# A change to a kernel

A Trainium2 kernel in raw Bass. Each change is traced through the code before it is run; then its result is given, and at the end why.

## The inputs

From the reference program:

~~~python
kernel_name = 'mk_lm_tower_d1_tok_ids1024_r4_5ae3b3'
~~~

The reference program's inputs, by name, type and shape:

~~~text
x: int32 [2, 2048]
L0_tok_U: float32 [25000, 64]
L0_tok_s: float32 [64]
L0_tok_Vt: float32 [64, 256]
L0_attn_keys: float32 [1, 1024, 256]
L0_attn_values: float32 [1, 1024, 256]
L0_attn_Wq_w: float32 [256, 256]
L0_attn_Wq_b: float32 [256]
L0_attn_Wk_w: float32 [256, 256]
L0_attn_Wk_b: float32 [256]
L0_attn_Wv_w: float32 [256, 256]
L0_attn_Wv_b: float32 [256]
L0_ffn_wg: float32 [256, 8]
L0_ffn_W: float32 [8, 256, 256]
L0_ffn_b: float32 [8, 256]
~~~

## The kernel

This version passes the check below. Parts that the changes do not touch are left out, as marked.

~~~python
# ... lines 1 to 5 stand in the diff
ACT = mybir.ActivationFunctionType
AX = mybir.AxisListType
F32 = mybir.dt.float32
BF16 = mybir.dt.bfloat16
I32 = mybir.dt.int32
P = 128
V, R = 25000, 64
H = 256
KC = H // P
B, S, T = 2, 2048, 1024
NH = 16
DH = H // NH
HG = 4
NG = NH // HG
SB = 512
NSB = S // SB
NBLK = B * NG * NSB
TT = T // P
J = 8
TG = P * J
NTG = B * S // TG
E = 8
CAP = B * S // E
EPS = 1e-5
SCALE = float(DH) ** -0.5
PIECES = (0, 0, 0, 1, 1, 2)
KPIECES = (0, 1, 2, 0, 1, 0)
KR = 16 * len(PIECES)
AHEAD = 13
# ... lines 35 to 40 stand in the diff
    def mark(self, ins):
        ins.then_inc(self.sem, 1)
        self.n += 1
        return self.n
    def link(self, ins):
        self.mark(ins)
        self.eng.wait_ge(self.sem, self.n)
def build(nc, x, U, s_rank, Vt, keys, values, Wq_w, Wq_b, Wk_w, Wk_b, Wv_w, Wv_b, wg, We, be, out):
    with ExitStack() as ctx:
        def sb(name, shape, dt=F32):
            return ctx.enter_context(nc.sbuf_tensor(name, shape, dt))
        def sem(name):
            return ctx.enter_context(nc.semaphore(name))
        q_dram = nc.dram_tensor("q_dram", (3, NBLK, HG * DH, SB), BF16).ap()
        k_dram = nc.dram_tensor("k_dram", (3, H, T), BF16).ap()
        a_dram = nc.dram_tensor("a_dram", (NBLK, P, SB), F32).ap()
        xd_dram = nc.dram_tensor("xd_dram", (E * CAP, PAY), F32).ap()
        rd_dram = nc.dram_tensor("rd_dram", (NBLK, HG, SB), F32).ap()
        res = sb("res", [P, NTG, J * H])
        kst = sb("kst", [P, NH * T], BF16)
        qst = sb("qst", [P, 4, HG, SB], BF16)
        vaug = sb("vaug", [P, NG, TT * HG * 32])
        vblk = sb("vblk", [P, TT, HG, 32])
        probs_area = sb("probs_area", [P, 2 * J * PAY])
        probs = probs_area[:, 0:4 * RING * SB].rearrange("p (r s) -> p r s", s=2 * SB)
        acc = sb("acc", [P, 2, SB])
# ... lines 67 to 73 left out
        mrow = sb("mrow", [P, 32], BF16)
        idx = sb("idx", [P, NTG * J], I32)
        srank = sb("srank", [R, 1])
        vt = sb("vt", [R, H])
        bq = sb("bq", [P, KC])
        bk = sb("bk", [P, KC])
        bv = sb("bv", [1, H])
        wgs = sb("wgs", [P, KC, E])
        early = sb("early", [P, 7680])
# ... lines 83 to 89 stand in the diff
        ri = sb("ri", [P, J], I32)
        rt = sb("rt", [P, J])
        rstd = sb("rstd", [P, 2, J])
        eidi = sb("eidi", [P, E], I32)
        eid = sb("eid", [P, E])
        rank8 = sb("rank8", [P, E])
        tidi = sb("tidi", [P, J], I32)
        tid = sb("tid", [P, J])
        lg = sb("lg", [P, J, E])
# ... lines 99 to 110 left out
        sidx = sb("sidx", [P, NTG, J], I32)
        pay_area = sb("pay_area", [P, 2 * J * PAY])
        oidx = sb("oidx", [P, 4, HG], I32)
        empty = sb("empty", [P, 4, HG])
        nmr = sb("nmr", [P, 2, J])
        def view(k):
            return probs[:, 2 * k:2 * k + 2, :].rearrange("p a b -> p (a b)")
        y_v = view(0).rearrange("p (j h) -> p j h", j=J)
        yT_v = view(1).rearrange("p (k t) -> p k t", k=KC)
        q32_v = view(2).rearrange("p (k t) -> p k t", k=KC)
        r_v = view(3).rearrange("p (k t) -> p k t", k=KC)
        kst32 = kst[:, :].bitcast(F32)
        flat = probs[:, :, :].rearrange("p a b -> p (a b)")
        pay = [a[:, n * J * PAY:(n + 1) * J * PAY].rearrange("p (j h) -> p j h", j=J)
               for a in (pay_area, probs_area) for n in range(2)]
        x_load = [p[:, 0:HG] for p in pay]
# ... lines 127 to 132 stand in the diff
        rdb = [early[:, 4608:6656], vaug[:, 0:2].rearrange("p a b -> p (a b)")]
        y2T = [a.rearrange("p (k t) -> p k t", k=KC) for a in
               [rdb[0]] + 3 * [vaug[:, 2:4].rearrange("p a b -> p (a b)")]]
        xe_T = [vaug[:, 2 + n].rearrange("p (c t) -> p c t", c=KC) for n in range(2)]
        we_load = kst32[:, 0:4096].rearrange("p (e c h) -> p e c h", e=E, c=KC)
        we_T = kst32[:, 4096:8192].rearrange("p (e n) -> p e n", e=E)
        flat = res[:, :, :].rearrange("p g n -> p (g n)")
        y_out = flat[:, 0:4096].rearrange("p (e n h) -> p e n h", e=4, n=HG)
        y_sum = flat[:, 4096:6144].rearrange("p (e n h) -> p e n h", e=2, n=HG)
        bb = flat[:, 6144:7168].rearrange("p (e h) -> p e h", e=4)
        we_now = flat[:, 7168:8192].rearrange("p (e n) -> p e n", e=2)
        ps = ctx.enter_context(nc.psum_tensor("ps", [P, 8, 512], F32))
        MAX_BANK, PV_BANK = 3, 7
        EXP_BANK = (0, 1, 2, 1)
        EXP_BACK = (4, 2, 4, 2)
# ... lines 148 to 154 stand in the diff
            lg_shifted ex_ready cnt_ready pre_ready sidx_ready scattered x_loaded0 x_loaded1 x_loaded2 x_loaded3
            xT_ready xT_kept e_ready0 e_ready1 y_free0 y_free1 e_chain y_chain y_out_ready we_kept
            out_stored0 out_stored1 out_stored2 out_stored3 base_stored den_loaded we_loaded rden_ready rden_stored
            h2_ready num_scaled weT_ready weT_kept rstd_ready zset p_chain ohs sp_go pool_go pe_go dve_go""".split()
        sm = {n: sem(n) for n in names}
        def stand(eng, name):
            eng.sem_inc(sm[name], 1)
        block = ctx.enter_context(nc.Block())
        @block.sync
        def _(sp):
            sp.dma_start(idx[:, :].rearrange("p (b h j) -> p b h j", b=B, j=J),
                         x.rearrange("b (h p j) -> p b h j", p=P, j=J)).then_inc(sm["idx_loaded"], 16)
            for n, w in ((1, Wk_w), (0, Wq_w), (2, Wv_w)):
                sp.dma_start(wload[:, n], w.rearrange("(c p) h -> p c h", p=P)).then_inc(sm["w_loaded"], 16)
                if n == 1:
                    sp.dma_start(keys_in, keys.rearrange("o (n p) h -> p (o n) h", p=P)).then_inc(sm["keys_loaded"], 16)
            sp.dma_start(bq[:, :], Wq_b.rearrange("(c p) -> p c", p=P), allow_slow_non_contiguous=True).then_inc(sm["c_loaded"], 16)
            sp.dma_start(bk[:, :], Wk_b.rearrange("(c p) -> p c", p=P), allow_slow_non_contiguous=True).then_inc(sm["c_loaded"], 16)
            sp.dma_start(bv[:, :], Wv_b.rearrange("(o h) -> o h", o=1)).then_inc(sm["c_loaded"], 16)
            sp.dma_start(srank[:, :], s_rank.rearrange("(r o) -> r o", o=1), allow_slow_non_contiguous=True).then_inc(sm["c_loaded"], 16)
            sp.dma_start(vt[:, :], Vt).then_inc(sm["c_loaded"], 16)
            sp.dma_start(wgs[:, :, :], wg.rearrange("(c p) e -> p c e", p=P)).then_inc(sm["c_loaded"], 16)
# ... lines 177 to 183 stand in the diff
                             k_dram[pc].rearrange("(h i) t -> i h t", i=DH)).then_inc(sm["k_stacked"], 16)
            def store_q(g):
                sp.wait_ge(sm["q_split"], g + 2)
                for r in range(3):
                    for c in range(KC):
# ... lines 189 to 195 stand in the diff
                    sp.dma_start(qst[16 * r:16 * r + 16, ds(i % 4, 1)].rearrange("p o j s -> p (o j) s"),
                                 q_dram[pc, ds(i, 1)].rearrange("o (j i) s -> (o i) j s", i=DH)
                                 ).then_inc(sm["q_loaded"], 16)
            def load_v(i, half):
                n = HALF_V
                sp.dma_start(vblk[:, 4 * half:4 * half + 4].rearrange("p t j c -> p (t j c)"),
                             vaug[:, ds((i // NSB) % NG, 1), half * n:(half + 1) * n].rearrange("p o n -> p (o n)")
                             ).then_inc(sm["vb_loaded" if half else "va_loaded"], 16)
            def load_m(i):
                sp.wait_ge(sm["mrow_ready"], i + 1)
                for c in range(2):
                    row = qst[KR + c:KR + c + 1, ds(i % 4, 1)].rearrange("p o j (t q s) -> p (o j t) q s", q=4, s=32)
                    for q in range(4):
                        sp.dma_start(row[:, :, q, :], mrow[32 * q + 16 * c:32 * q + 16 * c + 16, :]
                                     ).then_inc(sm["m_loaded"], 16)
            HALF_V = 4 * HG * 32
            store_q(0)
            store_q(1)
            sp.wait_ge(sm["q_pieces_stored"], 2 * 12 * 16)
            for i in range(3):
                load_q(i)
                if i < 2:
# ... lines 218 to 224 stand in the diff
            load_m(0)
            def store_acc(i):
                sp.wait_ge(sm["acc_ready"], i + 1)
                sp.dma_start(a_dram[ds(i, 1)].rearrange("o p s -> (o p) s"),
                             acc[:, ds(i % 2, 1)].rearrange("p o s -> p (o s)")).then_inc(sm["acc_stored"], 16)
            def block_sp(i, first=False, more_q=True, more=True, mid=None, end=None):
                sp.wait_ge(sm["pv_done"], TT * i)
                load_v(i, 1)
                if not first:
                    store_acc(i - 1)
                if more_q:
                    sp.wait_ge(sm["scores_ready"], HG * TT * i)
                    sp.wait_ge(sm["q_loaded"], 96 * (i + 3))
                    load_q(i + 3)
                if more:
                    load_m(i + 1)
                    if mid:
                        mid()
                    sp.wait_ge(sm["pv_done"], TT * i + 4)
                    load_v(i + 1, 0)
                if end:
                    end()
            block_sp(0, first=True)
# ... lines 248 to 257 stand in the diff
                sp.wait_ge(sm["rden_ready"], b + 1)
                sp.dma_start(rd_dram[n * b:n * (b + 1)].rearrange("n j s -> (n j) s"), rden[64 * b:64 * b + 64]
                             ).then_inc(sm["rden_stored"], 16)
            def load_att(g):
                for q in range(2):
                    for j in range(HG):
                        p0 = 64 * q + DH * j
                        n0 = 8 * g + 4 * q
                        sp.dma_start(num[g % 2][p0:p0 + DH].rearrange("p (n s) -> p n s", n=4),
                                     a_dram[n0:n0 + 4, 32 * j:32 * j + DH].rearrange("n x s -> x n s")
# ... lines 268 to 270 left out
                for q in range(2):
                    for j in range(HG):
                        p0 = 64 * q + DH * j
                        n0 = 8 * g + 4 * q
                        sp.dma_start(rdb[g % 2][p0:p0 + DH].rearrange("p (n s) -> p n s", n=4),
                                     rd_dram[n0:n0 + 4, j].unsqueeze(0).broadcast_to([DH, 4, SB])
                                     ).then_inc(sm[f"att_loaded{g}"], 16)
            def store_base(g):
                sp.wait_ge(sm["h2_ready"], g + 1)
                sp.dma_start(out[g * TG:(g + 1) * TG].rearrange("(p j) h -> p j h", p=P), pay[g][:, :, H:2 * H]
                             ).then_inc(sm["base_stored"], 16)
            def att0():
                store_rden(0)
                load_att(0)
            def att1():
# ... lines 286 to 300 stand in the diff
            sp.wait_ge(sm["lg_ready"], 1)
            load_att(2)
            sp.dma_start(we_load, We.rearrange("e (c p) h -> p e c h", p=P)).then_inc(sm["we_loaded"], 16)
            load_att(3)
            store_base(2)
            store_base(3)
            sp.wait_ge(sm["scattered"], NTG * J * 16)
            def load_expert(e, par):
                sp.dma_start(x_load[par], xd_dram[ds(e * CAP, CAP)].rearrange("(n p) h -> p n h", p=P)
                             ).then_inc(sm[f"x_loaded{par}"], 16)
                sp.dma_start(bb[:, par], be[ds(e, 1)].broadcast_to([P, H])).then_inc(sm[f"x_loaded{par}"], 16)
            sp.wait_ge(sm["base_stored"], NTG * 16)
# ... lines 313 to 318 left out
        def _(pool):
# ... lines 320 to 325 left out
                                       base=0, pattern=[[1, P]], channel_multiplier=-1))
            ch.link(pool.iota(eidi[:, :], [[1, E]], 0, 0))
            ch.link(pool.iota(tidi[:, :], [[1, J]], 1, J))
            ch.link(pool.tensor_copy(identb[:, :], ident[:, :]))
            ch.link(pool.tensor_copy(eid[:, :], eidi[:, :]))
            ch.link(pool.tensor_copy(tid[:, :], tidi[:, :]))
            pool.tensor_scalar(rank8[:, :], eid[:, :], -1.0, float(E), ALU.mult, ALU.add).then_inc(sm["const_made"], 1)
            pool.wait_ge(sm["idx_loaded"], 16)
            for g in range(NTG):
# ... lines 335 to 340 stand in the diff
                pool.dma_start(xd_dram[n * CAP:(n + 1) * CAP, :].rearrange("(p j) h -> p (j h)", p=P), zeros
                               ).then_inc(sm["zeroed"], 16)
            pool.wait_ge(sm["zeroed"], 16 * E)
            for g in range(2):
                pool.wait_ge(sm[f"att_loaded{g}"], 16 * 16)
                pool.tensor_tensor(num[g], num[g], rdb[g], ALU.mult).then_inc(sm["num_scaled"], 1)
                pool.wait_ge(sm["num_scaled"], g + 1)
                pool.tensor_tensor(pay[g][:, :, H:2 * H], res[:, g].rearrange("p (j h) -> p j h", j=J),
                                   num[g].rearrange("p (j h) -> p j h", j=J), ALU.add).then_inc(sm["h2_ready"], 1)
            pool.wait_ge(sm["zeroed"], 16 * E)
            for g in range(NTG):
# ... lines 352 to 356 left out
            pool.wait_ge(sm["base_stored"], 16 * NTG)
            with pool.Fori(0, E // 4) as u:
                for par in range(4):
                    pool.wait_ge(sm["y_out_ready"], 4 * u + par + 1)
                    stand(pool, "pool_go")
                    for n in range(4):
                        pool.indirect_dma_start(
                            out, bass.IndirectOffsetOnAxis(ap=oidx[:, par, n:n + 1], axis=0), y_out[:, par, n], None,
                            bounds_check=B * S - 1, oob_is_err=False).then_inc(sm[f"out_stored{par}"], 16)
# ... lines 366 to 368 left out
        def _(pe):
            pe.wait_ge(sm["w_loaded"], 48)
            pe.wait_ge(sm["const_made"], 1)
            for n, w in enumerate((1, 0, 2)):
                for k in range(KC):
                    for c in range(KC):
                        mm = pe.transpose(ps[:, n, (k * KC + c) * P:(k * KC + c + 1) * P],
                                          wload[:, w, c, k * P:(k + 1) * P], ident[:, :])
                mm.then_inc(sm["wT_ready"], 1)
            def turn_rows(st, src):
                for m in range(4):
                    k, q = m // 2, m % 2
                    if m >= 2:
                        pe.wait_ge(sm["turned_kept"], 4 * st + m - 1)
                    elif st:
                        pe.wait_ge(sm["projected_kept"], 4 * (st - 1) + m + 3)
                    for n in range(4):
                        mm = pe.transpose(ps[:, 6 + m % 2, n * P:(n + 1) * P], src[:, 4 * q + n, k * P:(k + 1) * P], ident[:, :])
                    mm.then_inc(sm["turned"], 1)
            def project(st, w):
                pe.wait_ge(sm["turned_kept"], 4 * st + 4)
                for m in range(4):
                    if m >= 2:
                        pe.wait_ge(sm["projected_kept"], 4 * st + m - 1)
                    if w == 2:
                        for u in range(2):
                            n, o = 2 * m + u, ps[:, 6 + m % 2, u * H:(u + 1) * H]
                            for k in range(KC):
                                pe.matmul(o, yT_v[:, k, n * P:(n + 1) * P], wT[:, 2, k, :], start=(k == 0), stop=False)
                            mm = pe.matmul(o, ones[0:1, :], bv[:, :], start=False, stop=True)
                    else:
                        c, n = m // 2, m % 2
                        for k in range(KC):
                            mm = pe.matmul(ps[:, 6 + m % 2, :], wT[:, w, k, c * P:(c + 1) * P],
                                           yT_v[:, k, n * 512:(n + 1) * 512], start=(k == 0), stop=(k == 1))
                    mm.then_inc(sm["projected"], 1)
            def embed(g):
# ... lines 406 to 408 left out
                for q in range(2):
                    for n in range(4):
                        mm = pe.transpose(ps[0:R, q, n * P:(n + 1) * P], gemb[:, g, 4 * q + n, :], ident[:, :])
# ... lines 412 to 415 left out
                for j in range(J):
                    mm = pe.matmul(ps[:, 2 + j // 2, (j % 2) * H:(j % 2 + 1) * H], uT[:, j * P:(j + 1) * P], vt[:, :],
# ... lines 418 to 427 left out
            pe.wait_ge(sm["c_loaded"], 6 * 16)
            embed(0)
            pe.wait_ge(sm["values_loaded"], 16)
            turn_rows(1, values_in)
            pe.wait_ge(sm["ones_made"], 1)
            project(1, 2)
            for g in range(1, NTG):
                embed(g)
# ... lines 436 to 442 stand in the diff
            def maximum(m, t, gi, u):
                if t == 0 and u == 0:
                    pe.wait_ge(sm["q_loaded"], 96 * (m + 1))
                hg = (m // NSB) % NG
                j, half, st = 2 * (t % 2) + u // 2, u % 2, t // 2
                if not (isinstance(gi, int) and gi == 0):
                    pe.wait_ge(sm["max_done"], 4 * gi + u - 3)
                pe.matmul(ps[:, MAX_BANK + u, :],
                          qst[0:KR, ds(m % 4, 1), j, st * P:(st + 1) * P].rearrange("p o s -> p (o s)"),
                          kst[0:KR, ds((hg * HG + j) * T + half * 512, 512)],
                          start=True, stop=True).then_inc(sm["max_ready"], 1)
            def score(i, t, j):
                hg = (i // NSB) % NG
                n = HG * TT * i + HG * t + j + 1 - EXP_BACK[j]
                if not (isinstance(n, int) and n < 1):
                    pe.wait_ge(sm["exp_done"], n)
                pe.matmul(ps[:, EXP_BANK[j], :], kst[0:KR + 2, ds((hg * HG + j) * T + t * P, P)],
                          qst[0:KR + 2, ds(i % 4, 1), j, :].rearrange("p o s -> p (o s)"),
                          start=True, stop=True).then_inc(sm["scores_ready"], 1)
            def pv(i, t):
                pe.wait_ge(sm["exp_done"], HG * (TT * i + t + 1))
                if t == 0:
                    pe.wait_ge(sm["va_loaded"], 16 * (i + 1))
                    pe.wait_ge(sm["acc_ready"], i)
                if t == 4:
                    pe.wait_ge(sm["vb_loaded"], 16 * (i + 1))
                for j in range(HG):
                    mm = pe.matmul(ps[32 * j:32 * j + 32, PV_BANK, :], vblk[:, t, j, :],
# ... lines 471 to 473 left out
            def block_pe(i, first=False, ahead=TT, extra={}):
                pe.wait_ge(sm["m_loaded"], 128 * (i + 1))
                for t in range(TT):
# ... lines 477 to 479 left out
                    for step in "s0 m0 s1 s2 m1 pv s3 m2 m3".split():
# ... lines 481 to 493 left out
            with pe.Fori(0, (NBLK - 4) // 2) as u:
                for par in range(2):
                    block_pe(2 * u + par + 1)
            block_pe(NBLK - 3)
            block_pe(NBLK - 2, ahead=2 * TT - AHEAD)
            TURN_BANK = ((3, 4, 5, 6), (0, 1, 2, 4), (3, 5, 6, 7), (0, 1, 2, 4))
            def turn_y2(g):
                pe.wait_ge(sm["y2_ready"], g + 1)
                for k in range(KC):
                    for q in range(2):
                        for n in range(4):
                            mm = pe.transpose(ps[:, TURN_BANK[g][2 * k + q], n * P:(n + 1) * P],
                                              pay[g][:, 4 * q + n, k * P:(k + 1) * P], ident[:, :])
                        mm.then_inc(sm["tT_ready"], 1)
            def logits(g):
                pe.wait_ge(sm["tT_kept"], 4 * g + 4)
                for j in range(J):
                    for k in range(KC):
                        mm = pe.matmul(ps[:, TURN_BANK[g][0], j * E:(j + 1) * E], y2T[g][:, k, j * P:(j + 1) * P], wgs[:, k, :],
                                       start=(k == 0), stop=(k == 1))
                mm.then_inc(sm["lg_ready"], 1)
            def prefix(g):
                pe.wait_ge(sm["cnt_ready"], g + 1)
                bank = TURN_BANK[g][0]
                pe.matmul(ps[:, bank, 64:64 + E], upper[:, :], cnt[:, :], start=True, stop=True)
                pe.matmul(ps[:, bank, 80:80 + E], ones[:, :], cnt[:, :], start=True, stop=True).then_inc(sm["pre_ready"], 1)
            def turn_we(experts):
                for e in experts:
                    if e >= 3:
                        pe.wait_ge(sm["weT_kept"], e - 2)
                    for k in range(KC):
                        for c in range(KC):
                            mm = pe.transpose(ps[:, 5 + e % 3, (k * KC + c) * P:(k * KC + c + 1) * P],
                                              we_load[:, e, c, k * P:(k + 1) * P], ident[:, :])
                    mm.then_inc(sm["weT_ready"], 1)
# ... lines 529 to 531 left out
            block_pe(NBLK - 1, ahead=0, extra={1: last_maxima, 4: lambda: logits(0), 7: lambda: prefix(0)})
            pv(NBLK - 1, TT - 1)
            pe.wait_ge(sm["exp_done"], HG * TT * NBLK)
            turn_y2(1)
            logits(1)
            prefix(1)
            pe.wait_ge(sm["acc_ready"], NBLK)
            pe.wait_ge(sm["sidx_ready"], 1)
            turn_y2(2)
# ... lines 541 to 553 stand in the diff
                for par in range(4):
                    e, half = 4 * u + par, par % 2
                    pe.wait_ge(sm[f"y_free{half}"], 2 * u + par // 2 + 1)
                    pe.wait_ge(sm[f"x_loaded{par}"], 32 * u + 32)
                    for k in range(KC):
                        for n in range(4):
                            mm = pe.transpose(ps[:, 2 * half + k, n * P:(n + 1) * P], x_load[par][:, n, k * P:(k + 1) * P],
                                              ident[:, :])
                        mm.then_inc(sm["xT_ready"], 1)
                    pe.wait_ge(sm["we_kept"], e + 1)
                    pe.wait_ge(sm["xT_kept"], 2 * e + 2)
                    for n in range(4):
                        o = ps[:, 4 + 2 * half + n // 2, (n % 2) * H:(n % 2 + 1) * H]
                        for k in range(KC):
# ... lines 568 to 572 left out
        def _(act):
            act.wait_ge(sm["c_loaded"], 6 * 16)
            def keep_turned(st):
                if st:
                    act.wait_ge(sm["projected"], 4 * st)
                for m in range(4):
                    act.wait_ge(sm["turned"], 4 * st + m + 1)
                    act.activation(yT_dst(st, m), ps_turned(st, m), ACT.Copy).then_inc(sm["turned_kept"], 1)
            def yT_dst(st, m):
                k, q = m // 2, m % 2
                if st < 2:
                    return yT_v[:, k, q * 512:(q + 1) * 512]
                return yT_v[:, k].rearrange("p (t j) -> p j t", j=J)[:, 4 * q:4 * q + 4]
# ... lines 586 to 604 stand in the diff
                    act.wait_ge(sm["projected"], 4 + m + 1)
                    for u in range(2):
                        dst = vaug[:, :, :].rearrange("p g (t j c) -> p g t j c", t=TT, j=HG)[:, :, 2 * m + u, :, 0:DH]
                        ins = act.activation(dst, ps[:, 6 + m % 2, u * H:(u + 1) * H].rearrange("p (g j c) -> p g j c", g=NG, j=HG),
                                             ACT.Relu)
                    ins.then_inc(sm["projected_kept"], 1)
            def keep_u(g):
                if g:
                    act.wait_ge(sm["emb_ready"], g)
                for q in range(2):
                    act.wait_ge(sm["uT_ready"], 2 * g + q + 1)
                    act.activation(uT[:, q * 512:(q + 1) * 512], ps[0:R, q, :], ACT.Identity, scale=srank[:, 0:1]
                                   ).then_inc(sm["uT_kept"], 1)
            def norm_rows(g):
                act.wait_ge(sm["prelude_rstd"], g + 1)
                act.wait_ge(sm["turned"], 4 * (g + 1))
                for j in range(J):
                    ins = act.activation(y_v[:, j, :], ps[:, 2 + j // 2, (j % 2) * H:(j % 2 + 1) * H], ACT.Identity,
                                         bias=nmr[:, g % 2, j:j + 1], scale=rstd[:, g % 2, j:j + 1])
                ins.then_inc(sm["y_ready"], 1)
            keep_turned(0)
            keep_projected(0, bk)
            keep_u(0)
            keep_turned(1)
            keep_v()
            norm_rows(0)
# ... lines 631 to 638 stand in the diff
            def exps(i, t, first=False):
                for j in range(HG):
                    act.wait_ge(sm["scores_ready"], HG * (TT * i + t) + j + 1)
                    if not (isinstance(i, int) and i == 0 and t < RING) and j == 0:
                        act.wait_ge(sm["pv_done"], TT * i + t - RING + 1)
                    act.activation(probs[:, 2 * (t % RING) + j // 2, (j % 2) * SB:(j % 2 + 1) * SB],
                                   ps[:, EXP_BANK[j], :], ACT.Exp, scale=SCALE).then_inc(sm["exp_done"], 1)
                    if j == HG - 2 and t == 0 and not first:
                        keep_acc(i - 1)
            def keep_acc(i):
                act.wait_ge(sm["pv_done"], TT * (i + 1))
                if not (isinstance(i, int) and i < 2):
                    act.wait_ge(sm["acc_stored"], 16 * (i - 1))
                act.activation(acc[:, ds(i % 2, 1)].rearrange("p o s -> p (o s)"), ps[:, PV_BANK, :], ACT.Copy
                               ).then_inc(sm["acc_ready"], 1)
            def shares(g):
                act.wait_ge(sm["lg_shifted"], g + 1)
                act.activation(ex[:, :, :], lg[:, :, :], ACT.Exp).then_inc(sm["ex_ready"], 1)
# ... lines 657 to 663 left out
            with act.Fori(1, NBLK // 2 - 1) as u:
                for par in range(2):
                    block_act(2 * u + par)
            block_act(NBLK - 2)
            block_act(NBLK - 1, extra={6: lambda: shares(0)})
            keep_acc(NBLK - 1)
            def norm_act(g):
                act.wait_ge(sm["rstd_ready"], g + 1)
                for j in range(J):
                    ins = act.activation(pay[g][:, j, 0:H], pay[g][:, j, H:2 * H], ACT.Identity,
                                         bias=nmr[:, g % 2, j:j + 1], scale=rstd[:, g % 2, j:j + 1])
                ins.then_inc(sm["y2_ready"], 1)
            def keep_y2(g):
                act.wait_ge(sm["lg_ready"], g)
                for n in range(4):
                    act.wait_ge(sm["tT_ready"], 4 * g + n + 1)
                    act.activation(y2T[g][:, n // 2, (n % 2) * 512:(n % 2 + 1) * 512], ps[:, ((0, 1, 2, 4), (3, 5, 6, 7))[g == 2][n], :],
                                   ACT.Copy).then_inc(sm["tT_kept"], 1)
            def keep_we(experts):
                for e in experts:
                    act.wait_ge(sm["weT_ready"], e + 1)
                    act.activation(we_T[:, e], ps[:, 5 + e % 3], ACT.Copy).then_inc(sm["weT_kept"], 1)
            keep_y2(1)
            shares(1)
# ... lines 688 to 699 stand in the diff
                    act.wait_ge(sm[f"e_ready{half}"], 2 * (2 * u + par // 2))
                    act.activation(we_now[:, half], we_T[:, ds(e, 1)].rearrange("p o n -> p (o n)"), ACT.Copy
                                   ).then_inc(sm["we_kept"], 1)
                    for k in range(KC):
                        act.wait_ge(sm["xT_ready"], 2 * e + k + 1)
                        act.activation(xe_T[half][:, k], ps[:, 2 * half + k], ACT.Copy).then_inc(sm["xT_kept"], 1)
        @block.vector
        def _(dve):
            dve.memset(ones[:, :], 1.0).then_inc(sm["ones_made"], 1)
            for w in range(3):
                dve.wait_ge(sm["wT_ready"], w + 1)
                dve.tensor_copy(wT[:, (1, 0, 2)[w]].rearrange("p c h -> p (c h)"), ps[:, w, :]).then_inc(sm["wT_kept"], 1)
            dve.memset(vaug[:, :, :], 1.0).then_inc(sm["ones_set"], 1)
            dve.memset(base[:, :], 0.0).then_inc(sm["ones_made"], 1)
            early_chain = Chain(dve, sm["n_chain"])
            def rsqrt_steps(link, rstd):
                link(dve.tensor_scalar(std[:, :], mv[:, :, 1], EPS, None, ALU.add))
                link(dve.tensor_scalar(ri[:, :], std[:, :].bitcast(I32), 1, None, ALU.arith_shift_right))
                link(dve.tensor_scalar(rstd.bitcast(I32), ri[:, :], -1.0, float(0x5f3759df), ALU.mult, ALU.add))
                for _ in range(3):
                    link(dve.tensor_tensor(rt[:, :], rstd, rstd, ALU.mult))
                    link(dve.tensor_tensor(rt[:, :], rt[:, :], std[:, :], ALU.mult))
                    link(dve.tensor_scalar(rt[:, :], rt[:, :], -0.5, 1.5, ALU.mult, ALU.add))
# ... lines 723 to 731 stand in the diff
                    early_chain.mark(dve.bn_stats(stats[:, j, :], ps[:, 2 + j // 2, (j % 2) * H:(j % 2 + 1) * H]))
                dve.wait_ge(sm["n_chain"], early_chain.n)
                for j in range(J):
                    early_chain.mark(dve.bn_aggr(mv[:, j, :], stats[:, j, :]))
                dve.wait_ge(sm["n_chain"], early_chain.n)
                rsqrt_steps(early_chain.link, rstd[:, g % 2])
                dve.scalar_tensor_tensor(out=nmr[:, g % 2], in0=mv[:, :, 0], scalar=-1.0, in1=rstd[:, g % 2],
                                         op0=ALU.mult, op1=ALU.mult).then_inc(sm["prelude_rstd"], 1)
                dve.wait_ge(sm["prelude_rstd"], g + 1)
            def add_rows(g):
                dve.wait_ge(sm["y_ready"], g + 1)
                dve.tensor_tensor(res[:, g], ps[:, 2:6, :].rearrange("p b n -> p (b n)"), y_v.rearrange("p j h -> p (j h)"),
                                  ALU.add).then_inc(sm["res_made"], 1)
# ... lines 745 to 756 stand in the diff
                    dve.wait_ge(sm["max_done"], 4 * TT * (m + 1))
                    dve.tensor_tensor(mxb[:, :], mx[:, ds(m % 2, 1), 0, :].rearrange("p o c -> p (o c)"),
                                      mx[:, ds(m % 2, 1), 1, :].rearrange("p o c -> p (o c)"), ALU.max
                                      ).then_inc(sm["max_chain"], 1)
                elif u == 1:
                    dve.wait_ge(sm["max_chain"], 2 * m + 1)
                    dve.tensor_scalar(mpc[:, 0:16], mxb[:, :], -1.0, None, ALU.mult).then_inc(sm["max_chain"], 1)
                elif u == 2:
                    dve.wait_ge(sm["max_chain"], 2 * m + 2)
                    dve.scalar_tensor_tensor(out=mpc[:, 16:32], in0=mxb[:, :], scalar=-1.0, in1=mpc[:, 0:16],
                                             op0=ALU.mult, op1=ALU.subtract).then_inc(sm["mpc_ready"], 1)
# ... lines 768 to 772 left out
            def block_dve(m, first=False, after=None):
                for t in range(TT):
                    for u in range(4):
                        j, half, st = 2 * (t % 2) + u // 2, u % 2, t // 2
                        dve.wait_ge(sm["max_ready"], 4 * (TT * m + t) + u + 1)
                        col = 4 * j + st
                        dve.tensor_reduce(mx[:, ds(m % 2, 1), half, col:col + 1].rearrange("p o c -> p (o c)"),
                                          ps[:, MAX_BANK + u, :], AX.X, ALU.max).then_inc(sm["max_done"], 1)
# ... lines 781 to 786 left out
            with dve.Fori(1, NBLK // 2 - 1) as u2:
                for par in range(2):
                    block_dve(2 * u2 + par)
            def invert0(t):
                if t == 1:
                    dve.wait_ge(sm["den_loaded"], 16)
                if 1 <= t <= 4:
                    dve.reciprocal(rden[0:64, (t - 1) * P:t * P], rden[0:64, (t - 1) * P:t * P]).then_inc(sm["t_chain"], 1)
# ... lines 795 to 797 left out
            block_dve(NBLK - 2, after=invert0)
            block_dve(NBLK - 1)
            for u in range(4):
                combine(NBLK - 1, u)
            n_chain = [4]
            def mark(ins):
                n_chain[0] += 1
                ins.then_inc(sm["t_chain"], 1)
            def settle():
                dve.wait_ge(sm["t_chain"], n_chain[0])
            def link(ins):
                mark(ins)
                settle()
# ... lines 811 to 826 left out
            def norm_dve(g):
                for j in range(J):
                    mark(dve.tensor_scalar(pay[g][:, j, 0:H], pay[g][:, j, H:2 * H], mv[:, j, 0:1], rstd[:, g % 2, j:j + 1],
                                           ALU.subtract, ALU.mult))
# ... lines 831 to 838 left out
            def keep_y2_dve(g):
                dve.wait_ge(sm["num_scaled"], g + 1)
                for n in range(4):
                    dve.wait_ge(sm["tT_ready"], 4 * g + n + 1)
                    dve.tensor_copy(y2T[g][:, n // 2, (n % 2) * 512:(n % 2 + 1) * 512], ps[:, TURN_BANK[g][n], :]
# ... lines 844 to 846 left out
            def shift_logits(g):
                bank = TURN_BANK[g][0]
                dve.wait_ge(sm["lg_ready"], g + 1)
                lps = ps[:, bank, 0:J * E].rearrange("p (j e) -> p j e", j=J)
                link(dve.tensor_reduce(c1[:, :], lps, AX.X, ALU.max))
                dve.tensor_tensor(lg[:, :, :], lps, bj(c1), ALU.subtract).then_inc(sm["lg_shifted"], 1)
            def route(g):
# ... lines 854 to 867 left out
                link(dve.tensor_tensor(loc[:, 0, :], ps[:, bank, 64:64 + E], base[:, :], ALU.add))
                for j in range(1, J):
                    link(dve.tensor_tensor(loc[:, j, :], loc[:, j - 1, :], oh[:, j - 1, :], ALU.add))
                link(dve.tensor_tensor(base[:, :], ps[:, bank, 80:80 + E], base[:, :], ALU.add))
                link(dve.tensor_tensor(loc[:, :, :], loc[:, :, :], oh[:, :, :], ALU.mult))
                link(dve.tensor_reduce(c2[:, :], loc[:, :, :], AX.X, ALU.add))
                link(dve.tensor_scalar(kept[:, :], c2[:, :], float(CAP), None, ALU.is_lt))
                mark(dve.tensor_tensor(pay[g][:, :, 2 * H], c1[:, :], kept[:, :], ALU.mult))
                mark(dve.tensor_copy(pay[g][:, :, 2 * H + 1], tid[:, :]))
                link(dve.scalar_tensor_tensor(out=slot[:, :], in0=c3[:, :], scalar=float(CAP), in1=c2[:, :],
                                              op0=ALU.mult, op1=ALU.add))
                link(dve.tensor_scalar(c2[:, :], kept[:, :], float(-2 * E * CAP), float(2 * E * CAP), ALU.mult, ALU.add))
                dve.tensor_tensor(sidx[:, g], slot[:, :], c2[:, :], ALU.add).then_inc(sm["sidx_ready"], 1)
                link(dve.tensor_scalar(tid[:, :], tid[:, :], float(TG), None, ALU.add))
            statistics(0)
            norm_dve(0)
            statistics(1)
            keep_y2_dve(0)
# ... lines 886 to 892 stand in the diff
            residual(2)
            statistics(2)
            rstd_for_act(2)
            residual(3)
            statistics(3)
            rstd_for_act(3)
            shift_logits(2)
            route(2)
            shift_logits(3)
            route(3)
            dve.wait_ge(sm["scattered"], 16 * NTG * J)
            dve.sem_inc(sm["y_free0"], 1)
            dve.sem_inc(sm["y_free1"], 1)
            with dve.Fori(0, E // 4) as u:
                for par in range(4):
# ... lines 908 to 911 left out
                    dve.tensor_scalar(empty[:, par], tok, 0.0, float(2 * B * S), ALU.is_equal, ALU.mult).then_inc(sm["e_chain"], 1)
# ... lines 913 to 915 left out
                    for n in range(2):
                        dve.wait_ge(sm[f"e_ready{half}"], 2 * (2 * u + par // 2) + n + 1)
                        dve.tensor_tensor(y_sum[:, half, 2 * n:2 * n + 2],
                                          ps[:, 4 + 2 * half + n].rearrange("p (n h) -> p n h", n=2),
# ... lines 920 to 931 left out
def kernel(**inputs):
    import numpy as _np
    import concourse.bacc as _bacc
    from concourse import mybir as _mybir
    from concourse.bass_utils import run_bass_kernel_spmd as _run
# ... lines 937 to 942 left out
    args.append(nc.dram_tensor("out_h", (B * S, H), _mybir.dt.float32, kind="ExternalOutput").ap())
    build(nc, *args)
    r = _run(nc, [arrays], core_ids=[0])
    return r.results[0]["out_h"].reshape(B, S, H)
~~~

## The check

Each version is built for the chip and then run in the instruction-level simulator with its race detector on. The run must end, and the outputs must be finite and agree with the reference within bounds. A version can fail by a data race, a semaphore race, a deadlock, NaN or inf, wrong values, a read of memory that it has not written, or a refusal by the build. The simulator fills memory that was never written with NaN and refuses most reads of bytes that still belong to an earlier tile.

## Change 1, to the kernel above

~~~diff
--- before.py
+++ after.py
@@ -1,5 +1,6 @@
 from contextlib import ExitStack
 import concourse.bass as bass
+import numpy as np
 from concourse import mybir
 from concourse.bass import ds
 ALU = mybir.AluOpType
@@ -35,6 +36,7 @@
 PAY = 2 * H + 2
 LAST = NBLK * TT
 RING = 4
+ONE_ONE = float(np.array([0x3F803F80], np.uint32).view(np.float32)[0])
 class Chain:
     def __init__(self, eng, sem):
         self.eng, self.sem, self.n = eng, sem, 0
@@ -83,7 +85,6 @@
         wload = early[:, 0:1536].rearrange("p (w c h) -> p w c h", w=3, c=KC)
         wT = early[:, 1536:3072].rearrange("p (w c h) -> p w c h", w=3, c=KC)
         uT = early[0:R, 3072:4096]
-        pieces = early[:, 4608:7680].bitcast(BF16).rearrange("p (r c t) -> p r c t", r=3, c=KC)
         stats = sb("stats", [P, J, 6])
         mv = sb("mv", [P, J, 2])
         std = sb("std", [P, J])
@@ -127,6 +128,10 @@
         zeros = pay_area[:, 0:HG * PAY]
         gemb = pay_area[:, HG * PAY:HG * PAY + NTG * J * R].rearrange("p (g j r) -> p g j r", g=NTG, j=J)
         keys_in = y_v
+        q32 = [q32_v, r_v]
+        pieces = [early[:, 4608:7680], pay_area[:, 2 * HG * PAY:2 * HG * PAY + 3072]]
+        pieces = [a.bitcast(BF16).rearrange("p (r c t) -> p r c t", r=3, c=KC) for a in pieces]
+        SLOT = (0, None, 1, 0, 1, 0)
         values_in = pay_area[:, 2 * HG * PAY:2 * HG * PAY + J * H].rearrange("p (j h) -> p j h", j=J)
         num = [early[:, 0:2048], early[:, 2048:4096]]
         rden = early[:, 4096:4608]
@@ -148,7 +153,7 @@
         names = """w_loaded c_loaded keys_loaded values_loaded idx_loaded const_made wT_ready wT_kept
             rows_gathered0 rows_gathered1 rows_gathered2 rows_gathered3 uT_ready uT_kept emb_ready
             prelude_rstd y_ready res_made turned turned_kept projected projected_kept q_split pieces_stored
-            k_stacked ones_set ones_made n_chain q_pieces_stored
+            k_stacked ones_set ones_row_set ones_made n_chain q_pieces_stored
             q_loaded va_loaded vb_loaded scores_ready exp_done pv_done max_ready max_done max_chain
             mpc_ready mrow_ready m_loaded acc_ready acc_stored
             zeroed att_loaded0 att_loaded1 att_loaded2 att_loaded3 t_chain y2_ready tT_ready tT_kept lg_ready
@@ -177,7 +182,7 @@
             sp.dma_start(values_in, values.rearrange("o (n p) h -> p (o n) h", p=P)).then_inc(sm["values_loaded"], 16)
             sp.wait_ge(sm["q_split"], 1)
             for r in range(3):
-                sp.dma_start(k_dram[r].rearrange("(c p) t -> p c t", p=P), pieces[:, r]).then_inc(sm["pieces_stored"], 16)
+                sp.dma_start(k_dram[r].rearrange("(c p) t -> p c t", p=P), pieces[0][:, r]).then_inc(sm["pieces_stored"], 16)
             sp.wait_ge(sm["pieces_stored"], 48)
             for r, pc in enumerate(KPIECES):
                 sp.dma_start(kst[16 * r:16 * r + 16, :].rearrange("p (h t) -> p h t", h=NH),
@@ -189,7 +194,7 @@
                         for hh in range(2):
                             n0 = (g // 2) * 16 + (g % 2) * 2 + (2 * c + hh) * 4
                             sp.dma_start(q_dram[r, n0:n0 + 2].rearrange("n p s -> p n s"),
-                                         pieces[64 * hh:64 * hh + 64, r, c].rearrange("p (n s) -> p n s", n=2)
+                                         pieces[SLOT[g + 2]][64 * hh:64 * hh + 64, r, c].rearrange("p (n s) -> p n s", n=2)
                                          ).then_inc(sm["q_pieces_stored"], 16)
             def load_q(i):
                 for r, pc in enumerate(PIECES):
@@ -218,7 +223,7 @@
                     sp.wait_ge(sm["q_loaded"], 96 * (i + 1))
             store_q(2)
             store_q(3)
-            sp.wait_ge(sm["ones_set"], 2)
+            sp.wait_ge(sm["ones_row_set"], 1)
             sp.wait_ge(sm["projected_kept"], 8)
             load_v(0, 0)
             sp.wait_ge(sm["q_pieces_stored"], NTG * 12 * 16)
@@ -248,10 +253,9 @@
             with sp.Fori(0, (NBLK - 6) // 2) as u:
                 for par in range(2):
                     block_sp(2 * u + par + 1)
-            def load_den(b):
-                n = NBLK // B
-                sp.wait_ge(sm["acc_stored"], 16 * n * (b + 1))
-                sp.dma_start(rden[64 * b:64 * b + 64], a_dram[n * b:n * (b + 1)].rearrange("n (j y) s -> (n j) y s", j=HG)[:, DH]
+            def load_den(lo, hi):
+                sp.wait_ge(sm["acc_stored"], 16 * hi)
+                sp.dma_start(rden[HG * lo:HG * hi], a_dram[lo:hi].rearrange("n (j y) s -> (n j) y s", j=HG)[:, DH]
                              ).then_inc(sm["den_loaded"], 16)
             def store_rden(b):
                 n = NBLK // B
@@ -286,15 +290,18 @@
                 sp.wait_ge(sm["vb_loaded"], 16 * (NBLK - 2))
                 load_att(1)
             def bases():
+                load_den(NBLK // B, NBLK - 1)
                 store_base(0)
                 store_base(1)
             block_sp(NBLK - 5)
-            block_sp(NBLK - 4, end=lambda: load_den(0))
+            block_sp(NBLK - 4, end=lambda: load_den(0, NBLK // B))
             block_sp(NBLK - 3, more_q=False, mid=att0, end=att1)
             block_sp(NBLK - 2, more_q=False)
             block_sp(NBLK - 1, more_q=False, more=False, end=bases)
+            sp.wait_ge(sm["acc_ready"], NBLK)
+            sp.dma_start(rden[P - HG:P], acc[DH:P:32, (NBLK - 1) % 2]).then_inc(sm["den_loaded"], 16)
             store_acc(NBLK - 1)
-            load_den(1)
+            sp.wait_ge(sm["acc_stored"], 16 * NBLK)
             sp.wait_ge(sm["pv_done"], TT * NBLK)
             sp.wait_ge(sm["num_scaled"], 2)
             store_rden(1)
@@ -335,6 +342,8 @@
                 for j in range(J):
                     pool.indirect_dma_start(gemb[:, g, j], None, U, bass.IndirectOffsetOnAxis(ap=idx[:, g * J + j:g * J + j + 1], axis=0)
                                             ).then_inc(sm[f"rows_gathered{g}"], 16)
+            pool.wait_ge(sm["const_made"], 1)
+            pool.memset(kst32[KR:KR + 32, :], ONE_ONE).then_inc(sm["ones_row_set"], 1)
             pool.wait_ge(sm["zset"], 1)
             pool.wait_ge(sm["k_stacked"], 6 * 16)
             for n in range(E):
@@ -436,7 +445,7 @@
                 token_group(g - 1)
             token_group(NTG - 1)
             pe.wait_ge(sm["k_stacked"], 6 * 16)
-            pe.wait_ge(sm["ones_set"], 2)
+            pe.wait_ge(sm["ones_row_set"], 1)
             pe.wait_ge(sm["res_made"], NTG)
             pe.wait_ge(sm["projected_kept"], 4 * (NTG + 2))
             pe.wait_ge(sm["const_made"], 1)
@@ -541,13 +550,13 @@
             logits(2)
             pe.wait_ge(sm["we_loaded"], 16)
             turn_we((0, 1, 2))
+            prefix(2)
             pe.wait_ge(sm["sidx_ready"], 2)
             turn_y2(3)
             logits(3)
-            prefix(2)
-            turn_we((3, 4, 5))
+            turn_we((3, 4))
             prefix(3)
-            turn_we((6, 7))
+            turn_we((5, 6, 7))
             pe.wait_ge(sm["weT_kept"], E)
             pe.wait_ge(sm["sidx_ready"], NTG)
             with pe.Fori(0, E // 4) as u:
@@ -586,19 +595,19 @@
             def ps_turned(st, m):
                 src = ps[:, 6 + m % 2, :]
                 return src if st < 2 else src.rearrange("p (j t) -> p j t", j=4)
-            def keep_projected(st, bias):
-                if st:
-                    act.wait_ge(sm["q_split"], max(st - 1, 1))
-                    if st == 2:
+            def keep_projected(st, bias, chunks=range(4)):
+                if st > 2 and chunks[0] == 0:
+                    act.wait_ge(sm["q_split"], st - 2)
+                    if st == 3:
                         act.wait_ge(sm["pieces_stored"], 48)
                     else:
-                        act.wait_ge(sm["q_pieces_stored"], 12 * 16 * (st - 2))
-                for m in range(4):
+                        act.wait_ge(sm["q_pieces_stored"], 12 * 16 * (st - 3))
+                for m in chunks:
                     c, n = m // 2, m % 2
                     act.wait_ge(sm["projected"], 4 * st + m + 1)
-                    act.activation(q32_v[:, c, n * 512:(n + 1) * 512], ps[:, 6 + m % 2, :], ACT.Relu, bias=bias[:, c:c + 1])
-                    act.activation(pieces[:, 0, c, n * 512:(n + 1) * 512], ps[:, 6 + m % 2, :], ACT.Relu, bias=bias[:, c:c + 1]
-                                   ).then_inc(sm["projected_kept"], 1)
+                    act.activation(q32[SLOT[st]][:, c, n * 512:(n + 1) * 512], ps[:, 6 + m % 2, :], ACT.Relu, bias=bias[:, c:c + 1])
+                    act.activation(pieces[SLOT[st]][:, 0, c, n * 512:(n + 1) * 512], ps[:, 6 + m % 2, :], ACT.Relu,
+                                   bias=bias[:, c:c + 1]).then_inc(sm["projected_kept"], 1)
             def keep_v():
                 act.wait_ge(sm["ones_set"], 1)
                 for m in range(4):
@@ -631,8 +640,9 @@
             for g in range(1, NTG):
                 keep_u(g)
                 keep_turned(g + 1)
-                keep_projected(g + 1, bq)
+                keep_projected(g + 1, bq, range(0, 2))
                 norm_rows(g)
+                keep_projected(g + 1, bq, range(2, 4))
             keep_turned(NTG + 1)
             keep_projected(NTG + 1, bq)
             act.wait_ge(sm["q_split"], NTG + 1)
@@ -688,12 +698,11 @@
             norm_act(2)
             keep_y2(2)
             keep_we((0, 1, 2))
+            shares(2)
             norm_act(3)
             keep_y2(3)
-            shares(2)
-            keep_we((3, 4, 5))
             shares(3)
-            keep_we((6, 7))
+            keep_we((3, 4, 5, 6, 7))
             with act.Fori(0, E // 4) as u:
                 for par in range(4):
                     e, half = 4 * u + par, par % 2
@@ -723,9 +732,10 @@
                     link(dve.tensor_tensor(rstd, rstd, rt[:, :], ALU.mult))
             def split(st):
                 dve.wait_ge(sm["projected_kept"], 4 * st + 4)
-                early_chain.link(dve.tensor_tensor(r_v, q32_v, pieces[:, 0], ALU.subtract))
-                early_chain.link(dve.tensor_copy(pieces[:, 1], r_v))
-                dve.tensor_tensor(pieces[:, 2], r_v, pieces[:, 1], ALU.subtract).then_inc(sm["q_split"], 1)
+                v, pc = q32[SLOT[st]], pieces[SLOT[st]]
+                early_chain.link(dve.tensor_tensor(v, v, pc[:, 0], ALU.subtract))
+                early_chain.link(dve.tensor_copy(pc[:, 1], v))
+                dve.tensor_tensor(pc[:, 2], v, pc[:, 1], ALU.subtract).then_inc(sm["q_split"], 1)
             def row_statistics(g):
                 dve.wait_ge(sm["emb_ready"], g + 1)
                 for j in range(J):
@@ -745,12 +755,13 @@
             split(0)
             dve.memset(zeros, 0.0).then_inc(sm["zset"], 1)
             row_statistics(0)
-            dve.memset(kst[KR:KR + 32, :], 1.0).then_inc(sm["ones_set"], 1)
             add_rows(0)
             for g in range(1, NTG):
                 row_statistics(g)
+                if g > 1:
+                    split(g)
                 add_rows(g)
-                split(g + 1)
+            split(NTG)
             split(NTG + 1)
             def combine(m, u):
                 if u == 0:
@@ -886,7 +897,7 @@
             norm_dve(1)
             shift_logits(0)
             route(0)
-            dve.wait_ge(sm["den_loaded"], 32)
+            dve.wait_ge(sm["den_loaded"], 48)
             dve.reciprocal(rden[64:P], rden[64:P]).then_inc(sm["rden_ready"], 1)
             shift_logits(1)
             route(1)
~~~

### Trace

1. Hunks in order.
- `import numpy`, `ONE_ONE`: a float with bits 0x3F803F80.
- `pieces` becomes two buffers (early[4608:7680], pay_area[4112:7184]). `q32 = [q32_v, r_v]`, `SLOT = (0, None, 1, 0, 1, 0)`.
- New semaphore `ones_row_set`. SP and PE wait on it instead of `ones_set` 2. The fill of kst rows 96..127 moves from Vector to Pool.
- SP stores use `pieces[0]` and `pieces[SLOT[g + 2]]`.
- `load_den(lo, hi)`: three loads of rden, the last straight from acc. Vector waits for `den_loaded` 48.
- PE and ACT tail: `prefix(2)`, `shares(2)`, `turn_we` and `keep_we` are reordered.
- `keep_projected` takes chunks; its waits shift by one stage. `split` works in place and runs at other points.

2. Fill. `kst32` has 8192 fp32 columns. Each word holds bf16 0x3F80 twice, hence 1.0 in both halves. KR = 96, so partitions 96..127 are written. The k loads write rows `16 * r` for six pieces, 0..95, so they are disjoint. Pool may write SBUF. PE reads rows 96 and 97 after `pe.wait_ge(sm["ones_row_set"], 1)`. Closed.

3. Does the lost `ones_set` 2 uncover vaug? SP's `load_v(0, 0)` still waits for `projected_kept` 8, which `keep_v` reaches after `act.wait_ge(sm["ones_set"], 1)`. That increment follows the memset of vaug. Closed by the chain.

4. Sizes. pieces[1] has 3·2·1024 bf16 = 3072 words: 4112+3072 = 7184 of pay_area's 8224. gemb ends at 2056+2048 = 4104, and zeros ends at 2056. The overlap is with values_in, 4112..6160. PE transposes those at stage 1. ACT first writes pieces[1] after `projected` reaches 9, and PE increments that after the transposes. Closed. pay[1] is written by Pool after `att_loaded1`, issued by SP long after its wait for `NTG * 12 * 16`.

5. Run of the splits. Stages in order: 0, 2, 3, 4, 5 give `q_split` 1..5. Vector runs split(0); the g=1 trip has none; g=2 runs split(2), g=3 split(3), then split(4), split(5). `store_q(g)` waits for g+2, which is stage g+2, slot 1,0,1,0. Those match. ACT's last wait, `q_split` 5, guards the reuse of probs.

6. Slot reuse. Stage 3 writes slot 0: it waits for `q_split` 1 and `pieces_stored` 48, stage 0's readers. Stage 4 writes slot 1: `q_split` 2 and `q_pieces_stored` 192. Stage 5 writes slot 0: `q_split` 3 and 384. The counts are right. `r_v` no longer carries a temporary: `tensor_tensor(v, v, pc[:, 0], ...)` is in place with the same pattern and each step is linked.

7. Can stage 4's 192 be met by the wrong DMAs? `store_q(0)` issues 12; SP then waits only for `q_split` 3 and issues 12 more on the same semaphore. Formerly stage 3's ACT waited for 192 before split(3) could come; now it waits for `pieces_stored` only. The Trainium skill's DMA page says that two DMAs in flight on one semaphore can pass a count early. So on paper the order is weaker.

8. How close is it? split(2) comes after row_statistics(2). Between split(2) and split(3) Vector runs add_rows(2) and row_statistics(3): eight bn_stats, eight bn_aggr, and a linked chain of over a dozen operations. Then split(3) itself takes three passes over 2048 columns. The 12 stores of 64 partitions cost a few microseconds, so they should have landed before the next 12 issue. The same form stands in the unchanged `keep_acc(i)`, which waits for `16 * (i - 1)` while `store_acc(i - 1)` may already have been issued, so the check evidently admits that form on one issuing queue. A residual risk remains, since q_pieces_stored groups hold 12 DMAs rather than one.

9. Deadlock in the chunked stage. ACT at g keeps chunks 0 and 1 of stage g+1, then norm_rows(g) waits for `prelude_rstd` g+1. Vector's row_statistics(g) needs embed(g), fed by keep_u(g), already issued. PE's chunk 2 of stage g+1 waits for `projected_kept` 4·(g+1)+1, already given. split(2) at g=2 needs 12, given in ACT's g=1 trip. split(3) needs 16, given in the g=2 trip, before keep_u(3). PE's token_group is left out; the printed waits form no cycle. norm_rows(g) still overwrites y_v after add_rows(g-1), since row_statistics(g) follows it on Vector.

10. Denominators. NBLK = 32. load_den(0,16) fills rden 0..63; load_den(16,31) fills 64..123 after `acc_stored` 496; acc[16:128:32] gives partitions 16, 48, 80, 112 into 124..127. `[:, DH]` picks row 16 of each 32, the same row. SP waits for `acc_ready` 32 first, and parity 31%2 = 1 is right. Step 32 sits in dim 0, as an operand's partitions must. Three loads make 48, matching Vector's wait. invert0's wait for 16 precedes the later loads: Vector must finish block 30's maxima before blocks 30 and 31 can run, and load_den(16,31) needs block 30's acc. The `acc_stored` 512 wait keeps load_att ordered.

11. Tail. PE: logits(2), turn_we(0,1,2), prefix(2), then `sidx_ready` 2 and turn_y2(3). prefix(2) needs `cnt_ready` 3, from route(2), which needs shares(2); ACT issues that after keep_we(0,1,2), fed by turn_we before it. shares(2) needs `lg_shifted` 3; Vector reaches it after rstd_for_act(3), needing neither norm_act(3) nor turn_y2(3) on its printed lines. route(2) uses bank 3, and turn_y2(3) uses banks 0, 1, 2, 4. Then shares(3) comes after keep_y2(3), prefix(3) after turn_we(3,4), whose kept counts 1 and 2 already stand. turn_we(5) needs 3. keep_we(3..7) drains in order. ex is rewritten only after `lg_shifted` 4, behind route(2) on Vector. Closed.

12. Weighing. The arithmetic of the fill, the slots, the partition ranges and the tail order hold. The riskiest access is ACT's stage-4 write of pieces[1] against store_q(0)'s reads, held by `act.wait_ge(sm["q_pieces_stored"], 12 * 16 * (st - 3))`. That line is exact if the twelve stores land before the next twelve, as the long Vector work between the splits makes likely. The forecast is a pass, with a semaphore race there as the main alternative.

Verdict before the run: it passes the check (chance of passing: 60 in 100).

### Result

The version failed with a semaphore race.

~~~text
SemaphoreRace: SP (I-89) increments semaphore 129:q_pieces_stored from 192 to 208 and is not ordered after Activation (I-4011)'s wait for it >= 192, which can be met by SP (I-76) (incremented it to 16), SP (I-77) (incremented it to 32), SP (I-78) (incremented it to 48), SP (I-79) (incremented it to 64), SP (I-80) (incremented it to 80), SP (I-81) (incremented it to 96), SP (I-82) (incremented it to 112), SP (I-83) (incremented it to 128), SP (I-84) (incremented it to 144), SP (I-85) (incremented it to 160), SP (I-86) (incremented it to 176), SP (I-87) (incremented it to 192) and also by SP (I-77) (incremented it to 32), SP (I-78) (incremented it to 48), SP (I-79) (incremented it to 64), SP (I-80) (incremented it to 80), SP (I-81) (incremented it to 96), SP (I-82) (incremented it to 112), SP (I-83) (incremented it to 128), SP (I-84) (incremented it to 144), SP (I-85) (incremented it to 16
~~~

## Trying a fix

Step 7 found this fault: I-76 to I-87 are `store_q(0)`'s twelve stores and I-89 belongs to `store_q(1)`, whose increment can stand in before Activation's wait for 192 is met. SP must wait for 192 between the two calls; the waits for 384 and 768 already separate the later groups.

~~~diff
--- before.py
+++ after.py
@@ -216,4 +216,5 @@
             HALF_V = 4 * HG * 32
             store_q(0)
+            sp.wait_ge(sm["q_pieces_stored"], 12 * 16)
             store_q(1)
             sp.wait_ge(sm["q_pieces_stored"], 2 * 12 * 16)
~~~

With the new wait, every increment of `store_q(1)` comes after all twelve that Activation's 192 counts. Stage 5's 384 is guarded by SP's existing wait before `store_q(2)`. The stores need nothing later from SP, so no cycle arises. What remains is a second fault hidden by the early stop, in the moved denominator loads, the reordered tail or a left-out line; the printed waits cover these, so a pass is likely. Chance of passing: 85 in 100.

The patched version passed the check.

The pass confirms that the wait between the two groups closes the race; the patched version was not run on a chip. It is a cure: 192 can now come only from `store_q(0)`. It gives up the overlap of the first two groups of stores. The cause errs in "the waits for 384 and 768 already separate the later groups": 384 separates group 1 from group 2, but 768 comes after `store_q(3)`. Groups 2 and 3 need no separation, since nothing printed waits for 576.

## Why change 1 failed

The rule that decides is the check's: an increment that a wait does not count must be ordered after the wait, or after the increments that it counts.

In the kernel before the change, stage 3 itself waited for that count. `split(3)` needed stage 3's output, so `store_q(1)` could not start before the wait was met.

The Trainium skill's DMA page states the chip's side: DMAs in flight on one semaphore can fill a count before the earlier one has landed. A chip could therefore overwrite pieces still being read.

The trace in hindsight. Step 7 found the place and the order. Step 8 then reduced it to a residual risk on two grounds, neither of which holds.

First, it estimated that the twelve stores "should have landed". Elapsed time is not an ordering edge, and no printed line of the failing version makes SP or Vector wait for `store_q(0)` before `store_q(1)`. The patched version adds that wait. Second, it took `keep_acc(i)` as proof that "the check evidently admits that form on one issuing queue". The message's alternative set, as far as it is printed, begins at I-77 and leaves out I-76, so it does not count twelve SP DMAs as finishing in issue order. Why `acc_stored` passes is not shown.

Step 6's "The counts are right" checked the totals, not who can supply them. Its 384 for stage 5 does hold: SP itself waits for `2 * 12 * 16` before `store_q(2)`. Step 12's "exact if the twelve stores land" made the verdict rest on timing.

To carry over. When a change lets a producer run one more stage ahead of a buffer's reuse wait, check whether the next DMA group on the same semaphore can be issued before that wait is met. If it can, the next group's increments must still be ordered after the increments that the wait counts, for instance by a wait for those before the next group is issued, directly or through another engine. A semaphore for each group also settles it. An estimate of elapsed time does not.
